# A change to a kernel

A Trainium2 kernel in raw Bass. Each change is traced through the code before it is run; then its result is given, and at the end why.

## The inputs

The reference program's inputs, by name, type and shape:

~~~text
L0_attn_x: float32 [2, 1024, 512]
L0_attn_Wq: float32 [512, 512]
L0_attn_Wk: float32 [128, 512]
L0_attn_Wv: float32 [128, 512]
L0_attn_Wo: float32 [512, 512]
L0_ffn_gate_w: float32 [512, 8]
L0_ffn_sw1: float32 [512, 704]
L0_ffn_sw2: float32 [704, 512]
L0_ffn_sw3: float32 [512, 704]
L0_ffn_rw1: float32 [8, 512, 352]
L0_ffn_rw2: float32 [8, 352, 512]
L0_ffn_rw3: float32 [8, 512, 352]
~~~

## The kernel

This version passes the check below.

~~~python
import numpy as np
import concourse.bass as bass
from concourse import mybir
P = 128
B, S, D = 2, 1024, 512
TOK = B * S
NT = TOK // P
DC = D // P
GRP = 512
NG = TOK // GRP
TPG = GRP // P
F, E, N_SHARED = 352, 8, 2
FS = F * N_SHARED
HID = FS + E * F
NCH = -(-HID // P)
SUPER = 4
NSUP = NCH // SUPER
SHARED_ONLY = FS // P
WCOL = 2 * D + D
NH, NKV = 16, 4
HD = D // NH
REP = NH // NKV
QT = S // P
SCALE = float(HD) ** -0.5
EPS = 1e-5
RSQRT_BITS = float(0x5F3759DF)
STK = 3 * HD
ROWS = STK + 2
VCOL = 2 * HD + 1
RING = 5
PBUF = 4
LAG = 4
F32 = mybir.dt.float32
F32R = mybir.dt.float32r
BF16 = mybir.dt.bfloat16
I32 = mybir.dt.int32
ALU = mybir.AluOpType
ACT = mybir.ActivationFunctionType
AX = mybir.AxisListType
def ACTIVATION(e, *args, **kw):
    return e.activation(*args, **kw)
def BN_AGGR(e, *args, **kw):
    return e.bn_aggr(*args, **kw)
def BN_STATS(e, *args, **kw):
    return e.bn_stats(*args, **kw)
def MATCH_REPLACE(e, *args, **kw):
    return e.match_replace(*args, **kw)
def MATMUL(e, *args, **kw):
    return e.matmul(*args, **kw)
def MAX(e, *args, **kw):
    return e.max(*args, **kw)
def MEMSET(e, *args, **kw):
    return e.memset(*args, **kw)
def RECIPROCAL(e, *args, **kw):
    return e.reciprocal(*args, **kw)
def SCALAR_TENSOR_TENSOR(e, *args, **kw):
    return e.scalar_tensor_tensor(*args, **kw)
def TENSOR_COPY(e, *args, **kw):
    return e.tensor_copy(*args, **kw)
def TENSOR_REDUCE(e, *args, **kw):
    return e.tensor_reduce(*args, **kw)
def TENSOR_SCALAR(e, *args, **kw):
    return e.tensor_scalar(*args, **kw)
def TENSOR_TENSOR(e, *args, **kw):
    return e.tensor_tensor(*args, **kw)
def TRANSPOSE(e, *args, **kw):
    return e.transpose(*args, **kw)
class Queue:
    def __init__(self, nc, ctx, name):
        self.sem = ctx.enter_context(nc.semaphore(f"{name}_done"))
        self.todo, self.count, self.seen = [], 0, {}
    def do(self, instruction, *args, tick=True, **kw):
        if tick:
            self.count += 1
            self.todo.append(lambda e: instruction(e, *args, **kw).then_inc(self.sem, 1))
        else:
            self.todo.append(lambda e: instruction(e, *args, **kw))
        return (self.sem, self.count) if tick else None
    def wait(self, *events):
        for event in events:
            if event is None:
                continue
            sem, value = event
            if self.seen.get(id(sem), 0) < value:
                self.seen[id(sem)] = value
                self.todo.append(lambda e, s=sem, v=value: e.wait_ge(s, v))
    def last(self):
        return (self.sem, self.count)
    def emit(self, engine):
        for step in self.todo:
            step(engine)
class Landing:
    def __init__(self, nc, ctx, name):
        self.sem, self.count = ctx.enter_context(nc.semaphore(name)), 0
    def start(self, queue, out, in_):
        self.count += 16
        queue.todo.append(lambda e: e.dma_start(out, in_).then_inc(self.sem, 16))
        return (self.sem, self.count)
def macaron(nc, ctx, x, ffn_w, gate_w, wqkv, wo, sel, rope, ident, comb, out):
    def place(name, shape, dt, at):
        at = -(-at // 32) * 32
        end = at + int(np.prod(shape[1:])) * (2 if dt == BF16 else 4)
        assert end <= nc.sbuf_usable_end, (name, end - nc.sbuf_usable_end)
        return nc.alloc_sbuf_tensor_at(name, list(shape), dt, offset=at), end
    QKV = D + 2 * NKV * HD
    x_at = -(-nc.sbuf_base // 64) * 64
    X, at = place("X", (P, NT, D), F32, x_at)
    identf, at = place("identf", (P, P), F32, at)
    identb, at = place("identb", (P, P), BF16, at)
    combS, at = place("combS", (VCOL, HD + 1), F32, at)
    mv, at = place("mv", (P, NT, 2), F32, at)
    stats, at = place("stats", (P, 2, 6), F32, at)
    rstd, at = place("rstd", (P, NT), F32, at)
    ve, at = place("ve", (P, NT), F32, at)
    nwt, at = place("nwt", (P, NT), F32, at)
    xt_at = -(-at // 32) * 32
    xTh, at = place("xTh", (P, B, DC, S), F32R, xt_at)
    xTl, at = place("xTl", (P, B, DC, S), F32R, at)
    xn_at = at
    xn, at = place("xn", (P, 2, D), F32, at)
    arena = at
    raw, at = place("raw", (P, WCOL), F32, arena)
    W, at = place("W", (P, RING, 2, WCOL), F32R, at)
    silu, at = place("silu", (P, 2, GRP), F32, at)
    hid, at = place("hid", (P, 2, GRP), F32, at)
    hidh, at = place("hidh", (P, 2, GRP), F32R, at)
    hidl, at = place("hidl", (P, 2, GRP), F32R, at)
    selS, at = place("selS", (P, NCH * P), BF16, at)
    cwT, at = place("cwT", (P, TOK), BF16, at)
    gf, at = place("gf", (P, DC, E), F32, at)
    gw, at = place("gw", (P, DC, VCOL), F32R, at)
    LT, at = place("LT", (P, GRP), F32, at)
    l16, at = place("l16", (P, NT, 2 * E), F32, at)
    r16, at = place("r16", (P, NT, 2 * E), F32, at)
    m8, at = place("m8", (P, NT, 8), F32, at)
    rmx, at = place("rmx", (P, NT), F32, at)
    rsm, at = place("rsm", (P, NT), F32, at)
    cw, at = place("cw", (P, NT, E), F32, at)
    cwb, at = place("cwb", (P, NT, P), BF16, at)
    KS, at = place("KS", (P, B, NKV, S), F32R, arena)
    V, at = place("V", (P, NT, NKV, VCOL), F32R, at)
    Wqkv, at = place("Wqkv", (P, 2, DC, QKV), F32R, at)
    qtok, at = place("qtok", (P, NT, D), F32, at)
    qtok_at = at - NT * D * 4
    OT, at = place("OT", (P, GRP), F32, at)
    wraw, _ = place("wraw", (P, DC, QKV), F32, qtok_at + (NT // 2) * D * 4)
    assert DC * QKV <= (NT // 2) * D
    qka, at = place("qka", (P, 2, NH + NKV, HD), F32, x_at)
    qkr, at = place("qkr", (P, 2, NH + NKV, HD), F32, at)
    kst, at = place("kst", (P, 2, NKV, STK), F32, at)
    ropeS, at = place("ropeS", (P, QT, 2, HD), F32, at)
    assert at <= x_at + 2 * TPG * D * 4
    Ph, at = place("Ph", (P, PBUF, 2 * GRP), F32R, x_at)
    Pl, at = place("Pl", (P, PBUF, 2 * GRP), F32R, at)
    assert at <= x_at + NT * D * 4
    TS, at = place("TS", (P, 2, REP, STK), F32, xn_at)
    nmf, at = place("nmf", (P, 3 * REP, QT), F32, at)
    assert at <= arena
    quarter = DC * S * 4
    QS = [place(f"QS{i}", (P, REP, S), F32R, xt_at + quarter * (0, 2, 1)[i])[0] for i in range(3)]
    PT, at = place("PT", (P, 3, 2 * GRP), F32, xt_at + 3 * quarter)
    nm, at = place("nm", (P, 3 * REP, 2 * QT), F32, at)
    MT, at = place("MT", (2 * QT, 2, P), F32, at)
    rL, at = place("rL", (P, 2, TPG), F32, at)
    assert at <= xn_at
    Wo, at = place("Wo", (P, 2, DC, D), F32R, arena + WCOL * 4 * (1 + 2 * (RING - 1)))
    woraw, at = place("woraw", (P, D), F32, at)
    assert at <= qtok_at
    PS = ctx.enter_context(nc.psum_tensor("PS", [P, 8, GRP], F32))
    x_home = nc.dram_tensor("x_home", (TOK, D), F32, kind="Internal").ap()
    pe, act, dve, pool, sp = (Queue(nc, ctx, n) for n in ("pe", "act", "dve", "pool", "sp"))
    in_id, in_comb, in_gate, in_sel, in_rope = (Landing(nc, ctx, n) for n in
                                                ("in_id", "in_comb", "in_gate", "in_sel", "in_rope"))
    in_raw = Landing(nc, ctx, "in_raw")
    in_wqkv = [Landing(nc, ctx, f"in_wqkv{c}") for c in range(DC)]
    in_wo = [Landing(nc, ctx, f"in_wo{c}") for c in range(3)]
    in_x = [Landing(nc, ctx, f"in_x{g}") for g in range(NG)]
    in_m = [Landing(nc, ctx, f"in_m{i}") for i in range(3 * REP)]
    out_home = [Landing(nc, ctx, f"out_home{g}") for g in range(NG)]
    out_x = [Landing(nc, ctx, f"out_x{g}") for g in range(NG)]
    bank_free = [None] * 8
    def mm3(dst, lh, ll, rh, rl, first, last):
        pe.do(MATMUL, dst, lh, rh, start=first, stop=False, tick=False)
        pe.do(MATMUL, dst, lh, rl, start=False, stop=False, tick=False)
        return pe.do(MATMUL, dst, ll, rh, start=False, stop=last, tick=last)
    def group_rows(dram, g):
        return dram[g * GRP:(g + 1) * GRP, :].rearrange("(t p) d -> p t d", p=P)
    def group_of_X(g):
        return X[:, g * TPG:(g + 1) * TPG, :]
    def tile_columns(t):
        return t // QT, slice((t % QT) * P, (t % QT + 1) * P)
    id_in = in_id.start(sp, identf[:], ident)
    X_ready = [in_x[g].start(sp, group_of_X(g), group_rows(x, g)) for g in range(NG)]
    comb_in = in_comb.start(sp, combS[:], comb)
    dve.wait(id_in)
    identb_ready = dve.do(TENSOR_COPY, identb[:], identf[:])
    def to_columns(t, src, src_ready, bank):
        b, cols = tile_columns(t)
        pe.wait(src_ready, bank_free[bank], id_in)
        for c in range(DC):
            turned = pe.do(TRANSPOSE, PS[:, bank, c * P:(c + 1) * P], src[:, c * P:(c + 1) * P], identf[:],
                           tick=(c == DC - 1))
        tile = PS[:, bank, :].rearrange("p (c n) -> p c n", c=DC)
        act.wait(turned)
        hi = act.do(ACTIVATION, xTh[:, b, :, cols], tile, ACT.Copy)
        dve.wait(turned, hi)
        lo = dve.do(TENSOR_TENSOR, xTl[:, b, :, cols], tile, xTh[:, b, :, cols], ALU.subtract)
        bank_free[bank] = lo
        return turned, lo
    xn_free = [None, None]
    def layer_norm(g, ready, banks):
        ts = slice(g * TPG, (g + 1) * TPG)
        tiles = range(g * TPG, (g + 1) * TPG)
        dve.wait(X_ready[g])
        st = [None, None]
        for t in tiles:
            if t == tiles[TPG // 2]:
                yield
            st[t % 2] = dve.do(BN_STATS, stats[:, t % 2, :], X[:, t, :])
            dve.wait(st[t % 2])
            done = dve.do(BN_AGGR, mv[:, t, :], stats[:, t % 2, :])
        dve.wait(done)
        r = dve.do(TENSOR_SCALAR, ve[:, ts], mv[:, ts, 1], EPS, None, ALU.add)
        dve.wait(r)
        r = dve.do(TENSOR_SCALAR, rstd[:, ts].bitcast(I32), ve[:, ts].bitcast(I32), -0.5, RSQRT_BITS,
                   ALU.mult, ALU.add)
        for step in range(4):
            if step == 2:
                yield
            for p, q in ((rstd, rstd), (nwt, ve)):
                dve.wait(r)
                r = dve.do(TENSOR_TENSOR, nwt[:, ts], p[:, ts], q[:, ts], ALU.mult)
            dve.wait(r)
            r = dve.do(TENSOR_SCALAR, nwt[:, ts], nwt[:, ts], -0.5, 1.5, ALU.mult, ALU.add)
            dve.wait(r)
            r = dve.do(TENSOR_TENSOR, rstd[:, ts], rstd[:, ts], nwt[:, ts], ALU.mult)
        dve.wait(r)
        waiting = None
        for t in tiles:
            dve.wait(xn_free[t % 2])
            n = dve.do(TENSOR_SCALAR, xn[:, t % 2, :], X[:, t, :], mv[:, t, 0:1], rstd[:, t:t + 1],
                       ALU.subtract, ALU.mult)
            if waiting:
                yield
                xn_free[waiting[0] % 2], _ = to_columns(*waiting, banks[waiting[0] % len(banks)])
            waiting = (t, xn[:, t % 2, :], n)
        yield
        xn_free[t % 2], ready[g] = to_columns(*waiting, banks[t % len(banks)])
    def finish(steps):
        for _ in steps:
            pass
    def ffn(x_ready, norm, arena_free, before_group, after_group):
        w_ready, w_free, raw_free = [None] * NCH, [None] * RING, [None]
        def weights(k):
            sp.wait(raw_free[0])
            got = in_raw.start(sp, raw[:], ffn_w[k])
            s = k % RING
            pool.wait(got, w_free[s])
            hi = pool.do(TENSOR_COPY, W[:, s, 0, :], raw[:])
            pool.wait(hi)
            raw_free[0] = w_ready[k] = pool.do(TENSOR_TENSOR, W[:, s, 1, :], raw[:], W[:, s, 0, :], ALU.subtract)
        for k in range(RING - 1):
            weights(k)
        yield
        sp.wait(*arena_free())
        pool.wait(*arena_free())
        got_gate = in_gate.start(sp, gf[:], gate_w)
        got_sel = in_sel.start(sp, selS[:], sel)
        weights(RING - 1)
        pool.wait(got_gate)
        z = pool.do(MEMSET, gw[:].bitcast(F32), 0.0)
        pool.wait(z)
        hi = pool.do(TENSOR_COPY, gw[:, :, 0:E], gf[:])
        pool.wait(hi)
        gate_ready = pool.do(TENSOR_TENSOR, gw[:, :, HD + 1:HD + 1 + E], gf[:], gw[:, :, 0:E], ALU.subtract)
        pad_ready = pool.do(MEMSET, l16[:], -1.0)
        z = pool.do(MEMSET, cwb[:], 0.0)
        pool.wait(z)
        ones_ready = pool.do(MEMSET, cwb[:, :, 3 * E:3 * E + 1], 1.0)
        cw_ready, lt_free = [None] * NG, [None]
        BG = 7
        def router(g):
            ts, gb, gs = slice(g * TPG, (g + 1) * TPG), g * GRP // S, slice(g * GRP % S, g * GRP % S + GRP)
            pe.wait(gate_ready, x_ready[g], bank_free[BG])
            for d in range(DC):
                for part in (xTh, xTl):
                    r = pe.do(MATMUL, PS[0:VCOL, BG, :], gw[:, d, :], part[:, gb, d, gs],
                              start=(d == 0 and part is xTh), stop=(d == DC - 1 and part is xTl))
            act.wait(r, lt_free[0])
            bank_free[BG] = r = act.do(ACTIVATION, LT[0:VCOL, :], PS[0:VCOL, BG, :], ACT.Copy)
            yield
            pe.wait(r, comb_in)
            for j in range(TPG):
                r = pe.do(MATMUL, PS[:, BG, j * E:(j + 1) * E], LT[0:VCOL, j * P:(j + 1) * P], combS[:, 0:E],
                          start=True, stop=True)
            lt_free[0] = r
            lg = PS[:, BG, 0:TPG * E].rearrange("p (t e) -> p t e", e=E)
            dve.wait(r)
            r = dve.do(TENSOR_REDUCE, rmx[:, ts], lg, AX.X, ALU.max)
            dve.wait(r, pad_ready)
            r = dve.do(TENSOR_TENSOR, l16[:, ts, 0:E], lg, rmx[:, ts].unsqueeze(2).broadcast_to([P, TPG, E]),
                       ALU.subtract)
            bank_free[BG] = r
            act.wait(r)
            r = act.do(ACTIVATION, l16[:, ts, 0:E], l16[:, ts, 0:E], ACT.Exp)
            yield
            dve.wait(r)
            r = dve.do(TENSOR_REDUCE, rsm[:, ts], l16[:, ts, 0:E], AX.X, ALU.add)
            dve.wait(r)
            dve.do(RECIPROCAL, rsm[:, ts], rsm[:, ts])
            for t in range(g * TPG, (g + 1) * TPG):
                r = dve.do(MAX, m8[:, t, :], l16[:, t, :])
            dve.wait(r)
            r = dve.do(MEMSET, m8[:, ts, 2:8], -1.0)
            dve.wait(r)
            for t in range(g * TPG, (g + 1) * TPG):
                r = dve.do(MATCH_REPLACE, r16[:, t, :], m8[:, t, :], l16[:, t, :], 0.0)
            yield
            dve.wait(r)
            r = dve.do(TENSOR_TENSOR, cw[:, ts], l16[:, ts, 0:E], r16[:, ts, 0:E], ALU.subtract)
            dve.wait(r)
            r = dve.do(TENSOR_TENSOR, cw[:, ts], cw[:, ts], rsm[:, ts].unsqueeze(2).broadcast_to([P, TPG, E]), ALU.mult)
            dve.wait(ones_ready)
            for part in range(3):
                dve.wait(r)
                dst = cwb[:, ts, part * E:(part + 1) * E]
                r = dve.do(TENSOR_COPY, dst, cw[:, ts])
                if part < 2:
                    dve.wait(r)
                    r = dve.do(TENSOR_TENSOR, cw[:, ts], cw[:, ts], dst, ALU.subtract)
            yield
            turned = PS[:, BG, 0:GRP // 2].bitcast(BF16)
            pe.wait(r, identb_ready, bank_free[BG])
            for j in range(TPG):
                r = pe.do(TRANSPOSE, turned[:, j * P:(j + 1) * P], cwb[:, g * TPG + j, :], identb[:])
            dve.wait(r)
            cw_ready[g] = bank_free[BG] = dve.do(TENSOR_COPY, cwT[:, g * GRP:(g + 1) * GRP], turned)
        silu_free, hid_free = [None] * 2, [None] * 2
        Y_free = [bank_free[j] for j in range(TPG)]
        BANK_A, BANK_B, BANK_M = 4, 5, 6
        beside = []
        def second(item):
            k, c, g, s, i, ready = item
            pe.wait(ready)
            first, last = c == 0, c == SUPER - 1
            w2h, w2l = W[:, s, 0, 2 * D:], W[:, s, 1, 2 * D:]
            for j in range(TPG):
                if first:
                    pe.wait(Y_free[j])
                dst, js = PS[:, j, :], slice(j * P, (j + 1) * P)
                pe.do(MATMUL, dst, hidh[:, i, js], w2h, start=first, stop=False, tick=False)
                pe.do(MATMUL, dst, hidh[:, i, js], w2l, start=False, stop=False, tick=False)
                done = pe.do(MATMUL, dst, hidl[:, i, js], w2h, start=False, stop=last)
                if last:
                    t = g * TPG + j
                    dve.wait(done)
                    Y_free[j] = X_ready[g] = dve.do(SCALAR_TENSOR_TENSOR, X[:, t, :], dst, 0.5, X[:, t, :],
                                                    ALU.mult, ALU.add)
            hid_free[i] = done
            if last and k == NCH - 1:
                after_group(g, beside)
            if g == NG - 1:
                w_free[s] = done
                if k + RING < NCH:
                    weights(k + RING)
        def advance():
            if beside and next(beside[0], "end") == "end":
                beside.pop(0)
        pending, step = [], 0
        for sup in range(NSUP):
            for g in range(NG):
                gb, gs = g * GRP // S, slice(g * GRP % S, g * GRP % S + GRP)
                if sup == 0 and g == 0:
                    beside += [norm(1), norm(2), router(0), norm(3)] + [router(n) for n in range(1, NG)]
                while x_ready[g] is None:
                    advance()
                for c in range(SUPER):
                    k = sup * SUPER + c
                    s, i = k % RING, step % 2
                    step += 1
                    routed = k >= SHARED_ONLY
                    while routed and cw_ready[g] is None:
                        advance()
                    pe.wait(w_ready[k], x_ready[g])
                    for bank, col in ((BANK_A, 0), (BANK_B, D)):
                        pe.wait(bank_free[bank])
                        for d in range(DC):
                            ws = slice(col + d * P, col + (d + 1) * P)
                            done = mm3(PS[:, bank, :], W[:, s, 0, ws], W[:, s, 1, ws],
                                       xTh[:, gb, d, gs], xTl[:, gb, d, gs], d == 0, d == DC - 1)
                        if bank == BANK_A:
                            a_done = done
                    b_done = done
                    advance()
                    if routed:
                        pe.wait(cw_ready[g], got_sel, bank_free[BANK_M])
                        m_done = pe.do(MATMUL, PS[:, BANK_M, :], selS[:, k * P:(k + 1) * P],
                                       cwT[:, g * GRP:(g + 1) * GRP], start=True, stop=True)
                    act.wait(a_done, silu_free[i])
                    sl = bank_free[BANK_A] = act.do(ACTIVATION, silu[:, i, :], PS[:, BANK_A, :], ACT.Silu)
                    dve.wait(sl, b_done, hid_free[i])
                    h = dve.do(TENSOR_TENSOR, hid[:, i, :], silu[:, i, :], PS[:, BANK_B, :], ALU.mult)
                    bank_free[BANK_B] = silu_free[i] = h
                    if routed:
                        dve.wait(h, m_done)
                        h = bank_free[BANK_M] = dve.do(TENSOR_TENSOR, hid[:, i, :], hid[:, i, :],
                                                       PS[:, BANK_M, :], ALU.mult)
                    dve.wait(h)
                    h = dve.do(TENSOR_COPY, hidh[:, i, :], hid[:, i, :])
                    dve.wait(h)
                    h = dve.do(TENSOR_TENSOR, hidl[:, i, :], hid[:, i, :], hidh[:, i, :], ALU.subtract)
                    pending.append((k, c, g, s, i, h))
                    if len(pending) > 1:
                        second(pending.pop(0))
                    advance()
        second(pending.pop(0))
        while beside:
            advance()
        for j in range(TPG):
            bank_free[j] = Y_free[j]
    def attention(h_ready, home):
        ends = [q.last() for q in (pe, act, dve, pool)]
        for q in (pe, act, dve, pool, sp):
            q.wait(*ends)
        w_ready = []
        got = [in_wqkv[c].start(sp, wraw[:, c, :], wqkv[:, c, :]) for c in range(DC)]
        for c in range(DC):
            act.wait(got[c])
            hi = act.do(ACTIVATION, Wqkv[:, 0, c, :], wraw[:, c, :], ACT.Copy)
            dve.wait(hi, got[c])
            w_ready.append(dve.do(TENSOR_TENSOR, Wqkv[:, 1, c, :], wraw[:, c, :], Wqkv[:, 0, c, :], ALU.subtract))
        vones = pool.do(MEMSET, V[:, :, :, HD:HD + 1].bitcast(F32), 1.0)
        pool.wait(vones)
        ones = pool.do(MEMSET, KS[STK:ROWS, :, :, :].bitcast(F32), 1.0)
        sp.wait(*home)
        got_rope = in_rope.start(sp, ropeS[:], rope)
        for q in (act, dve, pool):
            q.wait(*home)
        half = HD // 2
        NQK = NH + NKV
        kst_free, qk_free = [None, None], [None, None]
        k_hi, k_dup, queries = {}, {}, {}
        def project(t, bq):
            b, cols = tile_columns(t)
            pe.wait(h_ready[t // TPG], bank_free[bq], bank_free[bq + 1])
            v = PS[:, bq + 1, NKV * HD:2 * NKV * HD].rearrange("p (h d) -> p h d", d=HD)
            for part, n0, n1 in ((1, D, QKV), (0, 0, D)):
                for c in range(DC):
                    if part == 0 and c == 0:
                        act.wait(done, ones)
                        v_hi = act.do(ACTIVATION, V[:, t, :, 0:HD], v, ACT.Copy)
                    if c == DC // 2 or part == 0 and c == 0:
                        yield
                    pe.wait(w_ready[c])
                    done = mm3(PS[:, bq + part, 0:n1 - n0], xTh[:, b, c, cols], xTl[:, b, c, cols],
                               Wqkv[:, 0, c, n0:n1], Wqkv[:, 1, c, n0:n1], c == 0, c == DC - 1)
            i = t % 2
            qk = PS[:, bq:bq + 2, :].rearrange("p b n -> p (b n)")[:, 0:NQK * HD].rearrange("p (h d) -> p h d", d=HD)
            cos = ropeS[:, t % QT, 0:1, :].broadcast_to([P, NQK, HD])
            sin = ropeS[:, t % QT, 1:2, :].broadcast_to([P, NQK, HD])
            dve.wait(done, v_hi, got_rope, qk_free[i])
            dve.do(TENSOR_TENSOR, qkr[:, i, :, 0:half], qk[:, :, half:], sin[:, :, 0:half], ALU.mult)
            dve.do(TENSOR_TENSOR, qkr[:, i, :, half:], qk[:, :, 0:half], sin[:, :, half:], ALU.mult)
            products = dve.do(TENSOR_TENSOR, qka[:, i, :, :], qk, cos, ALU.mult)
            bank_free[bq] = bank_free[bq + 1] = dve.do(TENSOR_TENSOR, V[:, t, :, HD + 1:], v, V[:, t, :, 0:HD],
                                                       ALU.subtract)
            dve.wait(products)
            k = dve.do(TENSOR_TENSOR, qka[:, i, NH:, :], qka[:, i, NH:, :], qkr[:, i, NH:, :], ALU.add)
            act.wait(k, kst_free[i])
            k_hi[t] = act.do(ACTIVATION, kst[:, i, :, 0:HD].bitcast(F32R), qka[:, i, NH:, :], ACT.Copy)
            pool.wait(products)
            queries[t] = qk_free[i] = pool.do(TENSOR_TENSOR, qtok[:, t, :].rearrange("p (h d) -> p h d", d=HD),
                                              qka[:, i, 0:NH, :], qkr[:, i, 0:NH, :], ALU.add)
            pool.wait(k_hi[t])
            k_dup[t] = pool.do(TENSOR_COPY, kst[:, i, :, HD:2 * HD], kst[:, i, :, 0:HD])
        def split_keys(t):
            i = t % 2
            dve.wait(k_hi[t])
            return t, dve.do(TENSOR_TENSOR, kst[:, i, :, 2 * HD:].bitcast(F32R), qka[:, i, NH:, :],
                             kst[:, i, :, 0:HD], ALU.subtract)
        def turn_keys(t, ready):
            b, cols = tile_columns(t)
            bk = 6
            pe.wait(ready, k_dup[t], bank_free[bk])
            for h in range(NKV):
                tr = pe.do(TRANSPOSE, PS[0:STK, bk, h * P:(h + 1) * P], kst[:, t % 2, h, :], identf[:],
                           tick=(h == NKV - 1))
            kst_free[t % 2] = tr
            act.wait(tr)
            keys_ready[b] = bank_free[bk] = act.do(ACTIVATION, KS[0:STK, b, :, cols],
                                                   PS[0:STK, bk, :].rearrange("p (h n) -> p h n", n=P), ACT.Copy)
        keys_ready = [None, None]
        groups = [(b, g) for b in range(B) for g in range(NKV)]
        MISC, OB = 7, 6
        ts_free, mt_free = [None, None], [None, None]
        q_ready, m_ready = {}, {}
        pair_free, pairs, turn, stacks = {}, [], [0], [0]
        def stack_queries(n, t):
            b, g = groups[n]
            tile, i = b * QT + t, stacks[0] % 2
            stacks[0] += 1
            src = qtok[:, tile, g * REP * HD:(g + 1) * REP * HD].rearrange("p (h d) -> p h d", d=HD)
            (hi, op, extra), copy = ((act, ACTIVATION, (ACT.Copy,)), pool) if n < 2 else ((dve, TENSOR_COPY, ()), dve)
            hi.wait(queries[tile], ts_free[i])
            r = hi.do(op, TS[:, i, :, 0:HD].bitcast(F32R), src, *extra)
            copy.wait(r)
            dup = copy.do(TENSOR_COPY, TS[:, i, :, 2 * HD:], TS[:, i, :, 0:HD])
            dve.wait(r)
            r = dve.do(TENSOR_TENSOR, TS[:, i, :, HD:2 * HD].bitcast(F32R), src, TS[:, i, :, 0:HD], ALU.subtract)
            return n, t, i, dup, r
        def turn_queries(n, t, i, *ready):
            pe.wait(*ready, bank_free[MISC])
            for h in range(REP):
                tr = pe.do(TRANSPOSE, PS[0:STK, MISC, h * P:(h + 1) * P], TS[:, i, h, :], identf[:],
                           tick=(h == REP - 1))
            ts_free[i] = tr
            act.wait(tr)
            q_ready[(n, t)] = bank_free[MISC] = act.do(
                ACTIVATION, QS[n % 3][0:STK, :, t * P:(t + 1) * P],
                PS[0:STK, MISC, :].rearrange("p (h n) -> p h n", n=P), ACT.Copy)
        def take_pair():
            i = pairs[turn[0] % len(pairs)]
            turn[0] += 1
            pe.wait(pair_free.get(i))
            return i
        def row_max(n, h, t):
            b, g = groups[n]
            s = (n % 3) * REP + h
            i = take_pair()
            pe.wait(q_ready[(n, t)], keys_ready[b])
            for hf in range(2):
                done = pe.do(MATMUL, PS[:, i + hf, :], QS[n % 3][0:STK, h, t * P:(t + 1) * P],
                             KS[0:STK, b, g, hf * GRP:(hf + 1) * GRP], start=True, stop=True, tick=(hf == 1))
            dve.wait(done)
            pair_free[i] = dve.do(TENSOR_REDUCE, nmf[:, s, t:t + 1], PS[:, i:i + 2, :].rearrange("p b n -> p (b n)"),
                                  AX.X, ALU.max, negate=True)
        def split_max(n, h):
            s = (n % 3) * REP + h
            dve.wait(dve.last())
            hi = dve.do(TENSOR_COPY, nm[:, s, 0:QT].bitcast(F32R), nmf[:, s, :])
            dve.wait(hi)
            return n, h, dve.do(TENSOR_TENSOR, nm[:, s, QT:].bitcast(F32R), nmf[:, s, :], nm[:, s, 0:QT], ALU.subtract)
        def place_max(n, h, ready):
            s, j = (n % 3) * REP + h, h % 2
            pe.wait(ready, bank_free[MISC])
            tr = pe.do(TRANSPOSE, PS[0:2 * QT, MISC, 0:P], nm[:, s, :], identf[:])
            act.wait(tr, mt_free[j])
            bank_free[MISC] = r = act.do(ACTIVATION, MT[:, j, :], PS[0:2 * QT, MISC, 0:P], ACT.Copy)
            sp.wait(r)
            for part in range(2):
                m_ready[(n, h)] = mt_free[j] = in_m[s].start(
                    sp, QS[n % 3][STK + part:STK + part + 1, h, :].bitcast(F32).rearrange("p (t n) -> p t n", n=P),
                    MT[part * QT:(part + 1) * QT, j, :])
        pt_free, p_free, ot_free, rl_free = [None] * 3, [None] * PBUF, [None], [0]
        def scores(n, h, hf, pair, u):
            b, g = groups[n]
            i = take_pair()
            pe.wait(m_ready[(n, h)])
            for j in range(2):
                kt = 2 * pair + j
                done = pe.do(MATMUL, PS[:, i + j, :], KS[0:ROWS, b, g, kt * P:(kt + 1) * P],
                             QS[n % 3][0:ROWS, h, hf * GRP:(hf + 1) * GRP], start=True, stop=True, tick=(j == 1))
            act.wait(done, pt_free[u % 3])
            pair_free[i] = act.do(ACTIVATION, PT[:, u % 3, :], PS[:, i:i + 2, :].rearrange("p b n -> p (b n)"),
                                  ACT.Exp, scale=SCALE)
            return dict(n=n, h=h, hf=hf, pair=pair, u=u, ready=pair_free[i])
        def split_hi(w):
            u = w["u"]
            q, op, extra = (dve, TENSOR_COPY, ()) if hi_on_vector(w) else (act, ACTIVATION, (ACT.Copy,))
            q.wait(w["ready"], p_free[u % PBUF])
            w["ready"] = q.do(op, Ph[:, u % PBUF, :], PT[:, u % 3, :], *extra)
        def split_lo(w):
            u = w["u"]
            q = dve if lo_on_vector(w) else pool
            q.wait(w["ready"], p_free[u % PBUF])
            w["ready"] = pt_free[u % 3] = q.do(TENSOR_TENSOR, Pl[:, u % PBUF, :], PT[:, u % 3, :],
                                               Ph[:, u % PBUF, :], ALU.subtract)
        def hi_on_vector(w):
            return w["u"] % 4 == 1 or w["n"] == len(groups) - 1 and w["u"] % 4 == 3
        def lo_on_vector(w):
            return w["u"] % 4 == 2 or w["n"] == len(groups) - 1 and w["u"] % 4 != 0
        def values(w):
            n, h, hf, pair, u = (w[k] for k in ("n", "h", "hf", "pair", "u"))
            b, g = groups[n]
            pe.wait(w["ready"])
            if pair == 0:
                pe.wait(bank_free[OB])
            for j in range(2):
                kt = 2 * pair + j
                for k, part in enumerate((Ph, Pl)):
                    done = pe.do(MATMUL, PS[0:VCOL, OB, :], V[:, b * QT + kt, g, :],
                                 part[:, u % PBUF, j * GRP:(j + 1) * GRP],
                                 start=(kt == 0 and k == 0), stop=(kt == QT - 1 and k == 1), tick=(k == 1))
            p_free[u % PBUF] = done
            if pair == QT // 2 - 1:
                act.wait(done, ot_free[0])
                bank_free[OB] = r = act.do(ACTIVATION, OT[0:VCOL, :], PS[0:VCOL, OB, :], ACT.Copy)
                outputs.append((n, h, hf, r))
        def store_head(n, h, hf, r):
            b, g = groups[n]
            pe.wait(r, bank_free[MISC], comb_in)
            C = HD + 1
            for j in range(TPG):
                tr = pe.do(MATMUL, PS[:, MISC, j * C:(j + 1) * C], OT[0:VCOL, j * P:(j + 1) * P], combS[:],
                           start=True, stop=True, tick=(j == TPG - 1))
            ot_free[0] = tr
            o = PS[:, MISC, 0:TPG * C].rearrange("p (j w) -> p j w", w=C)
            q = rl_free[0] % 2
            rl_free[0] += 1
            dve.wait(tr)
            r = dve.do(RECIPROCAL, rL[:, q, :], o[:, :, HD])
            dve.wait(r)
            t0, c0 = b * QT + hf * TPG, (g * REP + h) * HD
            bank_free[MISC] = dve.do(TENSOR_TENSOR, qtok[:, t0:t0 + TPG, c0:c0 + HD], o[:, :, 0:HD],
                                     rL[:, q, :].unsqueeze(2).broadcast_to([P, TPG, HD]), ALU.mult)
        stacked = []
        for t in range(NT):
            tq = t - QT
            if tq == 0:
                pairs[:] = [4]
                pe.wait(bank_free[4], bank_free[5])
            if tq >= 0:
                turn_queries(*stacked.pop(0))
            steps = project(t, (t % 2) * 2)
            next(steps)
            if t > 0:
                turn_keys(*keys)
            if tq >= 0:
                turn_queries(*stacked.pop(0))
            for h in range(REP - 1):
                if tq >= 0:
                    row_max(0, h, tq)
                next(steps, None)
            if tq >= 0:
                row_max(0, REP - 1, tq)
            keys = split_keys(t)
            if 0 <= tq + 1 < QT:
                stacked += [stack_queries(n, tq + 1) for n in range(2)]
        turn_keys(*keys)
        for h in range(REP):
            place_max(*split_max(0, h))
        pairs[:] = [0, 2, 4]
        pe.wait(*bank_free[0:4])
        work, outputs, maxima = [], [], []
        u = 0
        for n in range(len(groups)):
            for un in range(2 * REP * (QT // 2)):
                h, hf, pair = un // QT, un // (QT // 2) % 2, un % (QT // 2)
                if work:
                    split_hi(work[-1])
                    if not lo_on_vector(work[-1]):
                        split_lo(work[-1])
                work.append(scores(n, h, hf, pair, u))
                if n + 1 < len(groups):
                    row_max(n + 1, un // QT, un % QT)
                if maxima:
                    place_max(*maxima.pop(0))
                if n + 1 < len(groups) and un % QT == QT - 1:
                    maxima.append(split_max(n + 1, un // QT))
                if len(work) > 1 and lo_on_vector(work[-2]):
                    split_lo(work[-2])
                if work[0]["u"] == u - LAG:
                    values(work.pop(0))
                if outputs and pair == 0:
                    store_head(*outputs.pop(0))
                if stacked:
                    turn_queries(*stacked.pop(0))
                if n + 2 < len(groups) and un % 4 == 2:
                    stacked.append(stack_queries(n + 2, un // 4))
                u += 1
            if maxima:
                place_max(*maxima.pop(0))
        split_hi(work[-1])
        for w in work[-2:]:
            if lo_on_vector(w) or w is work[-1]:
                split_lo(w)
        store_head(*outputs.pop(0))
        for w in work:
            values(w)
        store_head(*outputs.pop(0))
        for i in (0, 2, 4):
            bank_free[i] = bank_free[i + 1] = pair_free[i]
    def project_out(loaded):
        w_ready, use = [], {}
        for c in range(DC):
            i = c % 3
            sp.wait(use.get(i))
            got = in_wo[i].start(sp, raw[:, i * D:(i + 1) * D], wo[:, c, :])
            act.wait(got)
            hi = act.do(ACTIVATION, Wo[:, 0, c, :], raw[:, i * D:(i + 1) * D], ACT.Copy)
            dve.wait(hi, got)
            use[i] = dve.do(TENSOR_TENSOR, Wo[:, 1, c, :], raw[:, i * D:(i + 1) * D], Wo[:, 0, c, :], ALU.subtract)
            w_ready.append(use[i])
        sp.wait(*w_ready)
        heads_ready = dve.last()
        turned = []
        for t in range(NT + 2):
            if t < NT:
                turned.append((t, to_columns(t, qtok[:, t, :], heads_ready, 4 + t % 4)[1]))
            if len(turned) > 2 or t >= NT:
                tt, ready = turned.pop(0)
                b, cols = tile_columns(tt)
                bk, g = tt % 4, tt // TPG
                pe.wait(ready, bank_free[bk])
                for c in range(DC):
                    pe.wait(w_ready[c])
                    done = mm3(PS[:, bk, :], xTh[:, b, c, cols], xTl[:, b, c, cols], Wo[:, 0, c, :], Wo[:, 1, c, :],
                               c == 0, c == DC - 1)
                dve.wait(done, loaded[g])
                bank_free[bk] = X_ready[g] = dve.do(TENSOR_TENSOR, X[:, tt, :], PS[:, bk, :], X[:, tt, :], ALU.add)
                if tt % TPG == TPG - 1:
                    yield g
    x1_ready, h_ready, x3_ready = [None] * NG, [None] * NG, [None] * NG
    home = [None] * NG
    def to_attention(g, beside):
        sp.wait(X_ready[g])
        home[g] = out_home[g].start(sp, group_rows(x_home, g), group_of_X(g))
        beside.append(layer_norm(g, h_ready, [7]))
    steps = ffn_steps = ffn(x1_ready, lambda g: layer_norm(g, x1_ready, [7]), lambda: (), None, to_attention)
    next(ffn_steps)
    finish(layer_norm(0, x1_ready, [4, 5, 6, 7]))
    finish(ffn_steps)
    attention(h_ready, home)
    loop_done = [q.last() for q in (pe, act, dve, pool)]
    for q in (act, pool, sp, dve, pe):
        q.wait(*loop_done)
    loaded = [in_x[g].start(sp, group_of_X(g), group_rows(x_home, g)) for g in range(NG)]
    projecting = project_out(loaded)
    second_ffn = ffn(x3_ready, lambda g: layer_norm(g, x3_ready, [7]), lambda: (pe.last(),), None,
                     lambda g, beside: (sp.wait(X_ready[g]),
                                        out_x[g].start(sp, group_rows(out, g), group_of_X(g))))
    g = next(projecting)
    next(second_ffn)
    for g in projecting:
        if g == NG - 1:
            finish(layer_norm(0, x3_ready, [4, 5, 6, 7]))
    finish(second_ffn)
    for o in out_x:
        sp.wait((o.sem, o.count))
    block = ctx.enter_context(nc.Block())
    @block.sync
    def _(e):
        sp.emit(e)
    @block.tensor
    def _(e):
        pe.emit(e)
    @block.scalar
    def _(e):
        act.emit(e)
    @block.vector
    def _(e):
        dve.emit(e)
    @block.gpsimd
    def _(e):
        pool.emit(e)
def shape_constants():
    ident = np.eye(P, dtype=np.float32)
    sel = np.zeros((P, NCH * P), np.float32)
    for e in range(E):
        for part in range(3):
            sel[part * E + e, FS + e * F:FS + (e + 1) * F] = 1.0
    sel[3 * E, :FS] = 1.0
    inv = (1.0 / np.float32(10000.0) ** (np.arange(0, HD, 2, dtype=np.float32) / np.float32(HD))).astype(np.float32)
    ang = np.arange(S, dtype=np.float32)[:, None] * inv[None, :]
    cos = np.cos(ang).astype(np.float32)
    sin = np.sin(ang).astype(np.float32)
    rope = np.stack([np.concatenate([cos, cos], 1), np.concatenate([-sin, sin], 1)], 1)
    rope = np.ascontiguousarray(rope.reshape(QT, P, 2, HD).transpose(1, 0, 2, 3))
    comb = np.zeros((VCOL, HD + 1), np.float32)
    comb[:HD + 1] = np.eye(HD + 1)
    comb[HD + 1:, :HD] = np.eye(HD)
    return ident, sel, rope, comb
def kernel(**inputs):
    from contextlib import ExitStack
    import ml_dtypes
    import concourse.bacc as bacc
    from concourse.bass_utils import run_bass_kernel_spmd
    a = {k: np.asarray(v) for k, v in inputs.items()}
    w1 = np.concatenate([a["L0_ffn_sw1"], a["L0_ffn_rw1"].transpose(1, 0, 2).reshape(D, E * F)], axis=1)
    w3 = np.concatenate([a["L0_ffn_sw3"], a["L0_ffn_rw3"].transpose(1, 0, 2).reshape(D, E * F)], axis=1)
    w2 = np.concatenate([a["L0_ffn_sw2"], a["L0_ffn_rw2"].reshape(E * F, D)], axis=0)
    pad = NCH * P - HID
    def columns(w):
        w = np.pad(w, ((0, 0), (0, pad)))
        return w.reshape(DC, P, NCH, P).transpose(2, 1, 0, 3).reshape(NCH, P, D)
    ffn_w = np.concatenate([columns(w1), columns(w3), np.pad(w2, ((0, pad), (0, 0))).reshape(NCH, P, D)], axis=2)
    def rows(w):
        return w.reshape(DC, P, -1).transpose(1, 0, 2)
    ident, sel, rope, comb = shape_constants()
    arrays = {
        "x": a["L0_attn_x"].reshape(TOK, D),
        "ffn_w": ffn_w,
        "gate_w": rows(a["L0_ffn_gate_w"]),
        "wqkv": rows(np.concatenate([a["L0_attn_Wq"], a["L0_attn_Wk"], a["L0_attn_Wv"]], axis=0).T),
        "wo": rows(a["L0_attn_Wo"].T),
        "sel": sel.astype(ml_dtypes.bfloat16),
        "rope": rope,
        "ident": ident,
        "comb": comb,
    }
    arrays = {k: np.ascontiguousarray(v) for k, v in arrays.items()}
    nc = bacc.Bacc("TRN2", target_bir_lowering=False, num_devices=1)
    args = {k: nc.dram_tensor(k, v.shape, mybir.dt.from_np(v.dtype), kind="ExternalInput").ap()
            for k, v in arrays.items()}
    out = nc.dram_tensor("y", (TOK, D), F32, kind="ExternalOutput").ap()
    with ExitStack() as ctx:
        macaron(nc, ctx, out=out, **args)
    got = run_bass_kernel_spmd(nc, [arrays], core_ids=[0])
    return got.results[0]["y"].reshape(B, S, D)
~~~

## The check

Each version is built for the chip and then run in the instruction-level simulator with its race detector on. The run must end, and the outputs must be finite and agree with the reference within bounds. A version can fail by a data race, a semaphore race, a deadlock, NaN or inf, wrong values, a read of memory that it has not written, or a refusal by the build. The simulator fills memory that was never written with NaN and refuses most reads of bytes that still belong to an earlier tile.

## Change 1, to the kernel above

~~~diff
--- before.py
+++ after.py
@@ -440,39 +440,46 @@
         NQK = NH + NKV
         kst_free, qk_free = [None, None], [None, None]
         k_hi, k_dup, queries = {}, {}, {}
+        def rotary(t, src, h0, h1, done):
+            i, nh = t % 2, h1 - h0
+            qk = src[:, 0:nh * HD].rearrange("p (h d) -> p h d", d=HD)
+            cos = ropeS[:, t % QT, 0:1, :].broadcast_to([P, nh, HD])
+            sin = ropeS[:, t % QT, 1:2, :].broadcast_to([P, nh, HD])
+            dve.wait(done, got_rope, qk_free[i])
+            dve.do(TENSOR_TENSOR, qkr[:, i, h0:h1, 0:half], qk[:, :, half:], sin[:, :, 0:half], ALU.mult)
+            dve.do(TENSOR_TENSOR, qkr[:, i, h0:h1, half:], qk[:, :, 0:half], sin[:, :, half:], ALU.mult)
+            return dve.do(TENSOR_TENSOR, qka[:, i, h0:h1, :], qk, cos, ALU.mult)
+        def keys_and_values(t, bq, done):
+            i = t % 2
+            v = PS[:, bq + 1, NKV * HD:2 * NKV * HD].rearrange("p (h d) -> p h d", d=HD)
+            act.wait(done, ones)
+            v_hi = act.do(ACTIVATION, V[:, t, :, 0:HD], v, ACT.Copy)
+            products = rotary(t, PS[:, bq + 1, :], NH, NH + NKV, v_hi)
+            bank_free[bq + 1] = dve.do(TENSOR_TENSOR, V[:, t, :, HD + 1:], v, V[:, t, :, 0:HD], ALU.subtract)
+            dve.wait(products)
+            k = dve.do(TENSOR_TENSOR, qka[:, i, NH:, :], qka[:, i, NH:, :], qkr[:, i, NH:, :], ALU.add)
+            act.wait(k, kst_free[i])
+            k_hi[t] = act.do(ACTIVATION, kst[:, i, :, 0:HD].bitcast(F32R), qka[:, i, NH:, :], ACT.Copy)
+            pool.wait(k_hi[t])
+            k_dup[t] = pool.do(TENSOR_COPY, kst[:, i, :, HD:2 * HD], kst[:, i, :, 0:HD])
         def project(t, bq):
             b, cols = tile_columns(t)
             pe.wait(h_ready[t // TPG], bank_free[bq], bank_free[bq + 1])
-            v = PS[:, bq + 1, NKV * HD:2 * NKV * HD].rearrange("p (h d) -> p h d", d=HD)
             for part, n0, n1 in ((1, D, QKV), (0, 0, D)):
                 for c in range(DC):
                     if part == 0 and c == 0:
-                        act.wait(done, ones)
-                        v_hi = act.do(ACTIVATION, V[:, t, :, 0:HD], v, ACT.Copy)
+                        keys_and_values(t, bq, done)
                     if c == DC // 2 or part == 0 and c == 0:
                         yield
                     pe.wait(w_ready[c])
                     done = mm3(PS[:, bq + part, 0:n1 - n0], xTh[:, b, c, cols], xTl[:, b, c, cols],
                                Wqkv[:, 0, c, n0:n1], Wqkv[:, 1, c, n0:n1], c == 0, c == DC - 1)
+            products = rotary(t, PS[:, bq, :], 0, NH, done)
+            bank_free[bq] = products
             i = t % 2
-            qk = PS[:, bq:bq + 2, :].rearrange("p b n -> p (b n)")[:, 0:NQK * HD].rearrange("p (h d) -> p h d", d=HD)
-            cos = ropeS[:, t % QT, 0:1, :].broadcast_to([P, NQK, HD])
-            sin = ropeS[:, t % QT, 1:2, :].broadcast_to([P, NQK, HD])
-            dve.wait(done, v_hi, got_rope, qk_free[i])
-            dve.do(TENSOR_TENSOR, qkr[:, i, :, 0:half], qk[:, :, half:], sin[:, :, 0:half], ALU.mult)
-            dve.do(TENSOR_TENSOR, qkr[:, i, :, half:], qk[:, :, 0:half], sin[:, :, half:], ALU.mult)
-            products = dve.do(TENSOR_TENSOR, qka[:, i, :, :], qk, cos, ALU.mult)
-            bank_free[bq] = bank_free[bq + 1] = dve.do(TENSOR_TENSOR, V[:, t, :, HD + 1:], v, V[:, t, :, 0:HD],
-                                                       ALU.subtract)
-            dve.wait(products)
-            k = dve.do(TENSOR_TENSOR, qka[:, i, NH:, :], qka[:, i, NH:, :], qkr[:, i, NH:, :], ALU.add)
-            act.wait(k, kst_free[i])
-            k_hi[t] = act.do(ACTIVATION, kst[:, i, :, 0:HD].bitcast(F32R), qka[:, i, NH:, :], ACT.Copy)
             pool.wait(products)
             queries[t] = qk_free[i] = pool.do(TENSOR_TENSOR, qtok[:, t, :].rearrange("p (h d) -> p h d", d=HD),
                                               qka[:, i, 0:NH, :], qkr[:, i, 0:NH, :], ALU.add)
-            pool.wait(k_hi[t])
-            k_dup[t] = pool.do(TENSOR_COPY, kst[:, i, :, HD:2 * HD], kst[:, i, :, 0:HD])
         def split_keys(t):
             i = t % 2
             dve.wait(k_hi[t])
@@ -641,6 +648,8 @@
             place_max(*split_max(0, h))
         pairs[:] = [0, 2, 4]
         pe.wait(*bank_free[0:4])
+        for q in (act, dve):
+            q.wait(queries[NT - 1])
         work, outputs, maxima = [], [], []
         u = 0
         for n in range(len(groups)):
~~~

### Trace

1. Hunk by hunk:
   - `rotary` is new. It runs three Vector multiplies from one PSUM bank into `qkr` and `qka`, heads h0:h1, slot t%2.
   - `keys_and_values` is new. It covers the V split, key rotary, key add, `kst` hi and `k_dup`, and it sets `bank_free[bq + 1]`.
   - `project` calls `keys_and_values` at part 0, c 0. The queries are rotated at the end, and `bank_free[bq] = products`.
   - The old joint block is removed, with its wait `dve.wait(done, v_hi, got_rope, qk_free[i])`. The Pool order of `queries[t]` and `k_dup[t]` is swapped.
   - After the tile loop, act and dve wait on `queries[NT - 1]`.

2. Shapes and legality. HD=32, NH=16, NKV=4, D=512, QKV=768. Part 0 writes bank bq columns 0:512 (16 heads). Part 1 writes bank bq+1 columns 0:256, with keys in 0:128 and values in 128:256. The old joined view put heads 16..19 at bq+1 columns 0:128. `rotary(t, PS[:, bq + 1, :], NH, NH + NKV, v_hi)` slices 0:128 into 4 heads, and the query call slices 0:512 into 16. `cos` and `sin` broadcast to [P,4,32] and [P,16,32]. Each multiply has one PSUM input and one SBUF input, with fp32 output to SBUF, so the Vector limit of one PSUM tensor input holds. Values and operands match the old ones.

3. When does the moved block run? The yields fall at part 1 c=2, part 0 c=0 and part 0 c=2. The main loop's first `next` stops at the first yield, then `turn_keys(*keys)` runs for t-1. The h=0 `next` finishes part 1, calls `keys_and_values` and stops at the second yield. h=1 reaches the third, and h=2 ends the generator, including the query rotary. `split_keys(t)` comes after that, so `k_hi[t]` exists. `done` at the call is part 1's last ticked matmul.

4. Is the value path ordered? `act.wait(done, ones)` precedes `v_hi`. `rotary` waits on `v_hi`, and through it on part 1's matmuls. The Vector reads of bank bq+1 therefore follow both the Tensor writes and the Scalar read. V lo is on the same Vector queue behind that wait, so V hi is complete when it is read. Meanwhile the Tensor engine writes bank bq for part 0. The Trainium skill's PSUM page says different banks do not collide. No conflict there.

5. Bank release. For t=0 the banks are 0 and 1, for t=1 they are 2 and 3, and t=2 returns to 0 and 1. `bank_free[1]` is V lo, issued after the three reads of keys on Vector, a strict FIFO engine. `bank_free[0]` is the last of the three query products. `project(2)` waits on both before its first matmul. At t=15 banks 2 and 3 are released the same way, and `pe.wait(*bank_free[0:4])` covers reuse by `pairs[:] = [0, 2, 4]`.

6. Could key rotary at t overwrite slot i too early? Take t=2, i=0. Readers of `qka[:, 0, NH:]` from t=0 are Vector's key add, the Scalar copy `k_hi[0]` and the Vector `split_keys(0)`. Vector waited on `k_hi[0]` in `split_keys(0)`. `turn_keys(0)`, issued in iteration 1, made the Tensor engine wait on the split, and part 1's `done` at t=2 follows it on that queue. `qkr[:, 0, NH:]` was read by Vector's add, which `k_hi[0]` waited on. The query half is read by Pool, and `qk_free[0]` is waited on. The same holds for t=15 against t=13.

7. Read-after-write inside the block: `dve.wait(products)` comes before the key add, and the last product's count includes both `qkr` halves. `act.wait(k, kst_free[i])` comes before the `kst` hi write. At t=2, `kst_free[0]` was set by `turn_keys(0)`. That transpose waited on the split and on `k_dup[0]`, so all accesses to the old slot are finished. `pool.wait(k_hi[t])` orders the duplicate. At the end of `project`, `pool.wait(products)` orders the query add after the query products, whose own wait included part 0's `done`.

8. Did anything lean on Pool finishing queries before `k_dup`? Previously `k_dup[t]` implied `queries[t]`. `turn_keys` needs only `kst`. `stack_queries` waits explicitly on `queries[tile]`. The other candidate is overlaid memory. `Ph` begins at `x_at` and takes 4*1024*4 = 16384 bytes. `qka` takes 5120, `qkr` 5120, `kst` 3072 and `ropeS` 2048, 15360 in all, so every byte lies under `Ph`; `Pl` starts beyond them.

9. At t=15, Pool's query add reads `qka` and `qkr` while `k_dup[15]` no longer proves it done. Does a first `Ph` write race with it? `Ph` is written by `split_hi`, on Scalar or Vector only. Both queues received `q.wait(queries[NT - 1])` before the score loop, so the read is complete. That wait also carries the Vector query products, hence the `ropeS` reads. The kst transposes of t=15 precede the first scores on the Tensor queue, and `w["ready"]` carries them. Pool writes only `Pl`.

10. Other overlays. `nm` and `PT` lie in xTl for b=1. Vector's query rotary for t=15 waits on the last projection matmul before `split_max` writes `nm`. `PT` is written by Scalar after scores on the Tensor queue. QS0 and QS1 use b=0 quarters, read by projections t<8, and transposes from t=8 onward are later on the same queue. `wraw` lies under qtok tiles 8..15. Pool's write at t=8 follows products whose matmuls waited on all `w_ready`. These remain ordered.

11. Deadlock? Each added wait names a count already issued when the queues are built: `k` before its Scalar copy, `k_hi[t]` before `k_dup[t]`, `products` before the query add, `queries[15]` before the loop. An order in which every wait points backward has no cycle. The queues' semaphores are still one per engine with single increments, so no wait on them gains an ambiguous setter.

12. Weighing. The riskiest new access is the first `Ph` write over `qka`/`qkr` once the Pool order is swapped, and the `q.wait(queries[NT - 1])` line for act and dve closes it. Slot reuse is closed by `qk_free`, `kst_free`, the wait in `split_keys` and the Tensor engine's wait on the split in `turn_keys`, which part 1's `done` follows. No fault survives, so the forecast is that the version passes.

Verdict before the run: it passes the check (chance of passing: 94 in 100).

### Result

The version passed the check.

## Why change 1 passed

A near version failed with a data race:

~~~text
RaceCondition: Single-core race (core 0)
WRITE(Ph_89) without proper synchronization with prior op READ(qka_85) which is Pool instruction #117, but this WRITE is only synchronized with Pool instructions through #116.
Prior Instruction I-22615 :  PL TensorTensor wait:S[dve_done]>=1091 out=[dt.float32@qtok_82_set+7680:[[8192, 128], [1, 512]]] in=[dt.float32@qka_85_set+640:[[1280, 128], [1, 512]], dt.float32@qkr_86_set+640:[[1280, 128], [1, 512]]] op=AluOpType.add  update:S[pool_done]++1
[cut]
~~~

From that version to this one:

~~~diff
--- before.py
+++ after.py
@@ -649,4 +649,6 @@
         pairs[:] = [0, 2, 4]
         pe.wait(*bank_free[0:4])
+        for q in (act, dve):
+            q.wait(queries[NT - 1])
         work, outputs, maxima = [], [], []
         u = 0
~~~

The rule comes from the code and from the race message. `Ph` and `qka` both start at `x_at`, so a `Ph` write needs the last Pool read of `qka` and `qkr` to be complete.

In the kernel above, `k_dup[t]` followed `queries[t]` on Pool. `turn_keys` waits on `k_dup[t]`, so the later matmul and exp chain also covered the query add. The change issues `k_dup[15]` inside `keys_and_values`, ahead of `queries[15]`, and that implied order is lost.

The near version shows this. The Pool add that writes `qtok` at +7680 (15 × 512) and reads `qka` at +640 (slot 1) is instruction #117, while the `Ph` write is synchronized only through #116. By the issue order, #116 is `k_dup[15]` and #117 is `queries[15]`. The message does not print which engine wrote.

The query half of `qka` slot 1 is bytes 2560 to 4607. `Ph` slot 0 is bytes 0 to 4095, written by Scalar at u=0, and slot 1 is bytes 4096 to 8191, written by Vector at u=1. Both engines therefore need the order.

The added `for q in (act, dve):` with `q.wait(queries[NT - 1])` stands before the first `split_hi` and gives it to both.

On a chip. No chip run of this version is shown, and a pass in the simulator leaves that open.

The trace in hindsight. The forecast was right. Steps 8 and 9 decided it: they saw that `k_dup[15]` no longer proves the query add done, placed `qka` and `qkr` under `Ph`, and closed the write with the wait on both writing queues. The near run confirms that this danger is real, and the pass confirms that the wait orders it in the simulator.

Step 10 is false in "wraw lies under qtok tiles 8..15". DC × QKV is 4 × 768 = 3072 elements, which is six tiles of 512, so it lies under tiles 8 to 13. The ordering argument there stands. No step rested on left-out lines or a guess.

To carry over. When a split or reordering puts an engine's instructions in a new order, list every later access that relied on a wait for the old last one, including writes to overlaid buffers, and check that each queue writing there is ordered after the new last one, by its own wait or through a chain of waits.
